# A change to a kernel

A Trainium2 kernel in raw Bass. Each change is traced through the code before it is run; then its result is given, and at the end why.

## The reference

~~~python
import numpy as np
import jax
import jax.numpy as jnp
def _softmax(x, axis=-1):
    return jax.nn.softmax(x, axis=axis)
def _gelu(x):
    return jax.nn.gelu(x, approximate=True)
def _silu(x):
    return jax.nn.silu(x)
def _sigmoid(x):
    return jax.nn.sigmoid(x)
def _layernorm(x, axis=-1, eps=1e-05):
    m = jnp.mean(x, axis=axis, keepdims=True)
    v = jnp.var(x, axis=axis, keepdims=True)
    return (x - m) / jnp.sqrt(v + eps)
def _scatter_add(tgt, idx, src, axis=0):
    return tgt.at[idx].add(src)
def _segment_sum(src, seg, n):
    return jax.ops.segment_sum(src, seg, n)
kernel_name = 'mk_cond_resid_d2_seqx_r4_bf2331'
def setup_inputs(seed: int=0):
    np.random.seed(seed)
    _w = jnp.asarray
    def _rec_inputs():
        import jax
        import jax.numpy as jnp
        _rk = jax.random.key(seed)
        x = 7.22e-05 + 1 * jax.random.normal(jax.random.fold_in(_rk, 1), (8, 256, 1024), jnp.float32)
        _lenS = 256 - jax.random.randint(jax.random.fold_in(_rk, 7), (8,), 0, max(1, 256 // 4) + 1, jnp.int32)
        _lenS2 = 256 - jax.random.randint(jax.random.fold_in(_rk, 8), (8,), 0, max(1, 256 // 4) + 1, jnp.int32)
        condB_coeff = 0.00219231 + 0.0100837 * jax.random.normal(jax.random.fold_in(_rk, 11), (8,), jnp.float32)
        itok_B_2_6 = jax.random.randint(jax.random.fold_in(_rk, 13), (8,), 2, 7, jnp.int32)
        _validS = jnp.arange(256)[None, :] < _lenS[:, None]
        _validS2 = jnp.arange(256)[None, :] < _lenS2[:, None]
        _causal = jnp.tril(jnp.ones((256, 256), dtype=bool))
        mask_Bx4096x4096_ik1 = jnp.where(jnp.ones((8, 1024, 1024), dtype=bool), 1, 0).astype(jnp.int32)
        return (x, condB_coeff, itok_B_2_6, mask_Bx4096x4096_ik1)
    x, condB_coeff, itok_B_2_6, mask_Bx4096x4096_ik1 = _rec_inputs()
    def _L0_cond_setup():
        import jax, jax.numpy as jnp
        import numpy as np
        B, S, D_IN, D_OUT = (4, 128, 1024, 1024)
        key = jax.random.key(seed)
        k1, k2, k3, k4, k5 = jax.random.split(key, 5)
        hidden_states = jax.random.normal(k1, (B, S, D_IN), dtype=jnp.float32)
        W = jax.random.normal(k2, (D_OUT, D_IN), dtype=jnp.float32) * 0.02
        b = jax.random.normal(k3, (D_OUT,), dtype=jnp.float32) * 0.02
        coeff = jax.random.normal(k4, (B,), dtype=jnp.float32) * 0.01
        mask = jax.random.randint(k5, (B, D_IN, D_OUT), 0, 2, dtype=jnp.int32)
        return {'hidden_states': hidden_states, 'W': W, 'b': b, 'coeff': coeff, 'mask': mask}
    _L0_cond_all = _L0_cond_setup()
    _L0_cond_in = {k: v for k, v in _L0_cond_all.items() if k in ('W', 'b')}
    del _L0_cond_all
    def _L1_cond_setup():
        import jax, jax.numpy as jnp
        import numpy as np
        B, N, H, F = (4, 128, 1024, 2752)
        L, R, RANK = (1, 16, 16)
        SCALE = 0.5
        key = jax.random.key(seed)
        ks = jax.random.split(key, 12)
        nrm = lambda k, shape, fan: jax.random.normal(k, shape, jnp.float32) * fan ** (-0.5)
        inp = {'x': jax.random.normal(ks[0], (B, N, H), jnp.float32), 'W_gate': nrm(ks[1], (F, H), H), 'W_up': nrm(ks[2], (F, H), H), 'W_down': nrm(ks[3], (H, F), F), 'A_gate': nrm(ks[4], (L, R, RANK, H), H), 'B_gate': nrm(ks[5], (L, R, F, RANK), RANK), 'A_up': nrm(ks[6], (L, R, RANK, H), H), 'B_up': nrm(ks[7], (L, R, F, RANK), RANK), 'A_down': nrm(ks[8], (L, R, RANK, F), F), 'B_down': nrm(ks[9], (L, R, H, RANK), RANK), 'lora_indices': jax.random.randint(ks[10], (B,), 0, R), 'layer_idx': 0}
        return inp
    _L1_cond_all = _L1_cond_setup()
    _L1_cond_in = {k: v for k, v in _L1_cond_all.items() if k in ('W_gate', 'W_up', 'W_down', 'A_gate', 'B_gate', 'A_up', 'B_up', 'A_down', 'B_down')}
    del _L1_cond_all
    return {'x': x, 'condB_coeff': condB_coeff, 'itok_B_2_6': itok_B_2_6, 'mask_Bx4096x4096_ik1': mask_Bx4096x4096_ik1, 'L0_cond_W': _L0_cond_in['W'], 'L0_cond_b': _L0_cond_in['b'], 'L1_cond_W_gate': _L1_cond_in['W_gate'], 'L1_cond_W_up': _L1_cond_in['W_up'], 'L1_cond_W_down': _L1_cond_in['W_down'], 'L1_cond_A_gate': _L1_cond_in['A_gate'], 'L1_cond_B_gate': _L1_cond_in['B_gate'], 'L1_cond_A_up': _L1_cond_in['A_up'], 'L1_cond_B_up': _L1_cond_in['B_up'], 'L1_cond_A_down': _L1_cond_in['A_down'], 'L1_cond_B_down': _L1_cond_in['B_down']}
def reference(x, condB_coeff, itok_B_2_6, mask_Bx4096x4096_ik1, L0_cond_W, L0_cond_b, L1_cond_W_gate, L1_cond_W_up, L1_cond_W_down, L1_cond_A_gate, L1_cond_B_gate, L1_cond_A_up, L1_cond_B_up, L1_cond_A_down, L1_cond_B_down):
    import jax
    import jax.numpy as jnp
    def _L0_cond_ref(hidden_states, W, b, coeff, mask):
        import jax, jax.numpy as jnp
        import numpy as np
        B, S, D_IN, D_OUT = (4, 128, 1024, 1024)
        output = jnp.einsum('bsi,oi->bso', hidden_states, W) + b
        sign = (2 * mask - 1).astype(hidden_states.dtype)
        diff = jnp.einsum('bsi,bio->bso', hidden_states, sign)
        return output + diff * coeff[:, None, None]
    def _L1_cond_ref(x, W_gate, W_up, W_down, A_gate, B_gate, A_up, B_up, A_down, B_down, lora_indices, layer_idx):
        import jax, jax.numpy as jnp
        import numpy as np
        B, N, H, F = (4, 128, 1024, 2752)
        L, R, RANK = (1, 16, 16)
        SCALE = 0.5
        def lora_add(base, inp, A, B):
            Ab = A[layer_idx][lora_indices]
            Bb = B[layer_idx][lora_indices]
            t = jnp.einsum('bri,bni->bnr', Ab, inp)
            return base + jnp.einsum('bor,bnr->bno', Bb, t) * SCALE
        gate = lora_add(jnp.einsum('bnh,fh->bnf', x, W_gate), x, A_gate, B_gate)
        up = lora_add(jnp.einsum('bnh,fh->bnf', x, W_up), x, A_up, B_up)
        act = jax.nn.silu(gate) * up
        down = lora_add(jnp.einsum('bnf,hf->bnh', act, W_down), act, A_down, B_down)
        return down
    x = x + _L0_cond_ref(x, L0_cond_W, L0_cond_b, condB_coeff, mask_Bx4096x4096_ik1)
    x = x + _L1_cond_ref(x, L1_cond_W_gate, L1_cond_W_up, L1_cond_W_down, L1_cond_A_gate, L1_cond_B_gate, L1_cond_A_up, L1_cond_B_up, L1_cond_A_down, L1_cond_B_down, itok_B_2_6, 0)
    return x
_drawn_inputs = setup_inputs
def setup_inputs(seed=0):
    import zlib
    import numpy as np
    out = dict(_drawn_inputs(seed))
    spreads = {}
    factors = {'L0_cond_b': 2.909}
    for name, (base, spread) in spreads.items():
        noise = np.random.default_rng([zlib.crc32(name.encode()), seed]).standard_normal(out[name].shape)
        drawn = base * np.exp(spread * noise) if base else spread * noise
        out[name] = jnp.asarray(drawn.astype(out[name].dtype))
    for name, factor in factors.items():
        out[name] = (out[name] * factor).astype(out[name].dtype)
    return out
~~~

## The kernel

This version passes the check below. Parts that the changes do not touch are left out, as marked.

~~~python
from contextlib import ExitStack
import numpy as np
import concourse.bass as bass
from concourse import mybir
P = 128
B, S, H, F, ADAPTERS, RANK = 8, 256, 1024, 2752, 16, 16
LORA_SCALE = 0.5
BLOCKS, HALVES = 2, 2
N = HALVES * S
HT = H // P
KQ = HT // 2
FT = -(-F // P)
HALF = F % P
PAIRS = F // P
KP = PAIRS // 2
SEGS, SEGK = 5, 2
HP = HT // 2
assert 2 * HALF == P and FT == PAIRS + 1 and SEGS * SEGK == KP
# ... lines 19 to 30 stand in the diff
OPERANDS = ["b11", "b21", "b22", "t2", "t1", "t3", "t4"]
MOVING = {"p1": "b11", "p5": "t1", "p6": "t2", "p3": "b22", "p7": "t3", "p2": "b21", "p4": "t4",
          "q1": "b11", "q2": "b21", "q3": "b22", "q4": "t2"}
STORED = {MOVING[u]: i for i, u in enumerate(PRODUCTS)}
KP_ENTRIES = ["b12", "b11", "t1", "b22", "b21", "t3", "t2", "t4"]
# ... lines 36 to 39 left out
def pe_order():
    order = [("s", m) for m in range(2 * len(first_stage_order()))]
    for s in range(BLOCKS):
        order += [("g", s, 0, "p1"), ("g", s, 0, "p2")] + [("ta", s, k) for k in range(KQ)]
        order += [("g", s, 0, "p5")] + [("ta", s, k) for k in range(KQ, HT)]
        order += [("g", s, 0, u) for u in FIRST_PRODUCTS[3:]]
        for f in range(1, PAIRS):
            order += [("g", s, f, u) for u in PRODUCTS[:4]] + [("td", s, f - 1)]
# ... lines 48 to 50 left out
        for seg in range(SEGS):
# ... lines 52 to 59 left out
class Plan:
    def __init__(self):
        order = pe_order()
        self.done = {key: i + 1 for i, key in enumerate(order)}
        self.items = [key for key in order if key[0] in ("g", "d", "l")]
        self.index = {key: n for n, key in enumerate(self.items)}
# ... lines 66 to 68 left out
    def next_cells(self, last, is_wide, ring):
        if not is_wide:
            return [(last + 1) % ring]
        first = (last + 2) // 2 * 2 % ring
        return [first, first + 1]
    def place_items(self):
        self.slot, self.slot_free = {}, {}
        cell_user, last = {}, -1
        for key in self.items:
# ... lines 78 to 89 left out
        for key in self.items:
# ... lines 91 to 121 left out
def build(nc, x, mask, coeff, w0, bias, wgu, wgu_half, wd, wd_left, a_gu, a_down, b_gu, b_down, idx, ident, own,
# ... lines 123 to 127 left out
    at, done, slot_of, entry = plan.index, plan.done, plan.slot, plan.entry
# ... lines 129 to 135 left out
    with ExitStack() as ctx:
        def sb(stack, name, shape, dt):
            return stack.enter_context(nc.sbuf_tensor(name, shape, dt))
        def sem(name):
            return ctx.enter_context(nc.semaphore(name))
# ... lines 141 to 144 left out
        bias_sb = sb(ctx, "bias_sb", [P, HT], f32)
# ... lines 146 to 152 left out
        with ExitStack() as first:
            xs = [sb(first, f"xs{s}", [P, HT * 2, 2 * N], f32r) for s in range(BLOCKS)]
            m_raw = sb(first, "m_raw", [P, M_RING, H], f32)
            m_hi = sb(first, "m_hi", [P, S_RING, H], f32r)
            m_lo = sb(first, "m_lo", [P, S_RING, H], f32r)
            w_in = sb(first, "w_in", [P, 2, H], f32)
            x_in = sb(first, "x_in", [P, XIN_RING, N], f32)
            x1_out = sb(first, "x1_out", [P, X1_RING, N], f32)
# ... lines 161 to 164 left out
        with ExitStack() as ring:
# ... lines 166 to 168 left out
            with ExitStack() as gate:
# ... lines 170 to 175 left out
                p1c = sb(gate, "p1c", [P, N], f32)
                p5c = sb(gate, "p5c", [P, N], f32)
                u2c = sb(gate, "u2c", [P, N], f32)
                g1 = sb(gate, "g1", [P, N], f32)
# ... lines 180 to 203 left out
        ps = [ctx.enter_context(nc.psum_tensor(f"ps{i}", [P, N], f32)) for i in range(8)]
# ... lines 205 to 222 left out
        pe_done = sem("pe_done")
        coeff_in, ident_in, late_in, idx_in = sem("coeff_in"), sem("ident_in"), sem("late_in"), sem("idx_in")
        coeffs_ready = sem("coeffs_ready")
        x0_loaded, x_loaded = sems("x0_loaded", 2 * HT), sems("x_loaded", XIN_RING)
        xh_ready, xl_ready = sem("xh_ready"), sem("xl_ready")
        w_loaded, w_ident = sems("w_loaded", 2), sem("w_ident")
        m_loaded = sems("m_loaded", M_RING)
        sign_ready, m_ready, m_hi_ready, m_lo_ready = sem("sign_ready"), sem("m_ready"), sem("m_hi_ready"), sem("m_lo_ready")
        x1_made = sem("x1_made")
        x1_stored = sems("x1_stored", X1_RING)
        fx_loaded = sems("fx_loaded", FX_RING)
        form_t, form_h, form_l = sem("form_t"), sem("form_h"), sem("form_l")
        raw_loaded = sems("raw_loaded", D_RAW)
        s_made, hi_ready, lo_ready = sem("s_made"), sem("hi_ready"), sem("lo_ready")
        a_loaded, ad_loaded, b_loaded = sem("a_loaded"), sem("ad_loaded"), sems("b_loaded", 2)
        lw_h, lw_l = sem("lw_h"), sem("lw_l")
        bw_h, bw_l = sem("bw_h"), sem("bw_l")
        ta_low, ta_sum, ta_own, t_hi, t_top = (sem(n) for n in ("ta_low", "ta_sum", "ta_own", "t_hi", "t_top"))
        t_ready, t_neg_ready = sem("t_ready"), sem("t_neg_ready")
        copied, c_made, silu_made, a_made = sem("copied"), sem("c_made"), sem("silu_made"), sem("a_made")
        tm, ot_h, ot_l = sem("tm"), sem("ot_h"), sem("ot_l")
        ot_stored = sems("ot_stored", OT_RING)
        a21_h, a21_l = sem("a21_h"), sem("a21_l")
        td_low, td_sum, td_pick, td_hi, td_ready = (sem(n) for n in ("td_low", "td_sum", "td_pick", "td_hi", "td_ready"))
# ... lines 247 to 265 stand in the diff
        stored, slot_user = [0] * OT_RING, {}
        for s in range(BLOCKS):
            names = [(s, kp, n) for kp in range(KP) for n in KP_ENTRIES] + [(s, KP, "b12"), (s, KP, "b11")]
            for i, e in enumerate(names):
                slot = (i + 1) % OT_RING
                ot_index[e], ot_slot[e], ot_before[e] = len(ot_index), slot, slot_user.get(slot)
                slot_user[slot] = e
                ot_turn[e] = stored[slot]
                stored[slot] += e[1] < KP and e[2] != "b12"
# ... lines 275 to 279 left out
        def left_bank(h, half):
            return ps[(0, 6, 3)[h % 3] + half]
# ... lines 282 to 306 left out
        def lw_use(key):
            _, s, i = key
# ... lines 309 to 322 left out
        def _(sp):
# ... lines 324 to 419 left out
        def _(pool):
# ... lines 421 to 426 left out
            def load_a_gu(adapter):
                for b in range(4):
                    src = a_gu[ds(adapter[b], 1), :, :].rearrange("a p (m n) -> (a p) m n", m=2)
                    dst = a_in[:, :, :].rearrange("p (h m b) n -> p h m b n", m=2, b=HALVES)[:, b // 2, :, b % 2, :]
# ... lines 431 to 515 left out
        def _(act):
            def copy(o, i):
                return nc.scalar.activation(o, i, ACT.Copy)
            def sign(m):
                s, o, b = chunks[m]
                act.wait_ge(m_loaded[m % M_RING], 16 * (m // M_RING + 1))
                nc.scalar.activation(m_raw[:, m % M_RING, :], m_raw_i[:, m % M_RING, :], ACT.Identity,
                                     bias=ncoeff[:, 4 * s + b:4 * s + b + 1], scale=coeff2[:, 4 * s + b:4 * s + b + 1]
                                     ).then_inc(sign_ready, 1)
            def matrix_hi(m):
                act.wait_ge(m_ready, m + 1)
                if m >= S_RING:
                    act.wait_ge(pe_done, done["s", m - S_RING])
                copy(m_hi[:, m % S_RING, :], m_raw[:, m % M_RING, :]).then_inc(m_hi_ready, 1)
            def x_hi(j):
# ... lines 531 to 538 left out
                    act.wait_ge(x_loaded[n % XIN_RING], 16 * (n // XIN_RING + 1))
                    src = x_in[:, n % XIN_RING, :]
                copy(xs[s][:, 2 * k, h * N:(h + 1) * N], src).then_inc(xh_ready, 1)
            def finish_x1(q):
                s, o, h = tiles1[q]
# ... lines 544 to 550 stand in the diff
                    act.wait_ge(form_t, form_t_count(s, name, k))
                else:
                    n = fx_index[s, (name, k)]
                    act.wait_ge(fx_loaded[n % FX_RING], 16 * (n // FX_RING + 1))
                copy(op_b[:, op_at(name, k, 0), :], fx_ap(s, (name, k))).then_inc(form_h, 1)
            def lora_a(key):
                _, s, i = key
                use = lw_use(key)
                if use >= LW_RING:
                    act.wait_ge(pe_done, done[lw_keys[use - LW_RING]])
                r = use % LW_RING * HALVES
                if key[0] == "ta":
                    act.wait_ge(a_loaded, 16 * 4 * (s + 1))
                    dst = lw[:, r:r + 2, 0:2 * R2].rearrange("p h (m r) -> p h m r", r=RANK)
                    src = a_in[:, :, i * RANK:(i + 1) * RANK].rearrange("p (h m) r -> p h m r", h=HALVES)
                    copy(dst, src).then_inc(lw_h, 1)
                else:
                    act.wait_ge(ad_loaded, 16 * 4 * (s + 1))
                    dst = lw[:, r:r + 2, :].rearrange("p h (b q r) -> p (h b) q r", q=4, r=RANK)
                    src = ad_in[:, :, i * RANK:(i + 1) * RANK]
                    copy(dst[:, :, 0, :], src)
                    copy(dst[:, :, 1, :], src).then_inc(lw_h, 1)
# ... lines 573 to 580 left out
            def prep(key):
                if plan.slot_free[key]:
                    act.wait_ge(pe_done, plan.slot_free[key])
                if key[0] == "l":
                    _, s, h = key
# ... lines 586 to 602 left out
                copy(slot_ap(hi, key), src).then_inc(hi_ready, 1)
            def operand_hi(e, src):
                if ot_before[e]:
                    s, kp, name = ot_before[e]
                    if kp == KP:
                        act.wait_ge(pe_done, last_left(s))
                    elif name in TD_TILE:
                        act.wait_ge(pe_done, done["td", s, 2 * kp + TD_TILE[name]])
                    if ot_turn[e]:
                        act.wait_ge(ot_stored[ot_slot[e]], 16 * ot_turn[e])
                copy(ot[:, 2 * ot_slot[e], :], src).then_inc(ot_h, 1)
            def form_t_gu(s):
                act.wait_ge(pe_done, done["ta", s, HT - 1])
                for n, half in enumerate((1, 0)):
                    low, t = ((u2, a32[:, 0, :]), (g1, g2))[n]
                    copy(low[0:2 * R2, :], ps[6 + half][2 * R2:4 * R2, :]).then_inc(ta_low, 1)
                    act.wait_ge(ta_own, 2 * (2 * s + n + 1))
                    for dst, r in ((t_gate[half], 0), (t_up[half], R2)):
                        copy(dst[R2:2 * R2, :], t[r:r + R2, :]).then_inc(t_hi, 1)
                act.wait_ge(t_ready, 4 * s + 2)
                nc.scalar.activation(t_neg[:, :], t_up[1][:, :], ACT.Copy, scale=-1.0).then_inc(t_neg_ready, 1)
            def store(s, hp, u):
                row, half = {"p3": (0, 1), "p7": (1, 1), "p2": (0, 0), "p4": (1, 0)}[u]
# ... lines 626 to 631 stand in the diff
                    n = HALVES * s + half
                    if n:
                        act.wait_ge(td_ready, 2 * n)
                    for b in range(2):
                        r, cols = 2 * DR * b, slice(b * S, (b + 1) * S)
                        nc.scalar.activation(td_w[r:r + DR, 0, cols], ps[6 + half][r + DR:r + 2 * DR, cols], ACT.Copy,
                                             scale=LORA_SCALE).then_inc(td_low, 1)
                    act.wait_ge(td_sum, 2 * (n + 1))
                    copy(td_h[:, :], td_w[0:DR, 1, :]).then_inc(td_hi, 1)
            def evict(key):
# ... lines 642 to 653 stand in the diff
                    elif u == "p1" and f % 2:
                        act.wait_ge(tm, tm_count(s, f // 2, "t1"))
                        operand_hi((s, f // 2, "t1"), t_sum[:, :])
                    if u == "q1":
                        lora_a(("td", s, PAIRS - 1))
                elif u == "p5":
                    if f:
                        act.wait_ge(c_made, c_count(s, f - 1, "c22"))
                    copy(p5c[:, :], ps[3 * (f % 2) + 1][:, :]).then_inc(copied, 1)
                    if f:
                        lora_a(("td", s, f - 1))
                elif u == "p6":
                    copy(u2c[:, :], ps[3 * (f % 2)][:, :]).then_inc(copied, 1)
                elif u == "p3":
                    act.wait_ge(c_made, c_count(s, f, "c12"))
                    nc.scalar.activation(g2[:, :], g2[:, :], ACT.Silu).then_inc(silu_made, 1)
                elif u == "p7":
                    if f > 1 and f % 2 == 0:
                        for name, src in (("t2", t_sum[:, :]), ("t4", a32[:, 0, :])):
# ... lines 673 to 680 stand in the diff
                    act.wait_ge(a_made, a_count(s, f, 0))
                    operand_hi((s, f // 2, ("b11", "b21")[f % 2]), a32[:, 0, :])
                    lora_b(s, f + 1)
                if u in ("q2", "q4"):
                    half = int(u == "q4")
                    gate, silu = ((g1, u2), (g2, p5c))[half]
                    act.wait_ge(c_made, c_count(s, f, ("c11", "c12")[half]))
                    nc.scalar.activation(silu[HALF:P, :], gate[0:HALF, :], ACT.Silu).then_inc(silu_made, 1)
                    act.wait_ge(a_made, a_count(s, f, half))
                    copy(act21[0:HALF, half * N:(half + 1) * N], a32[0:HALF, 0, :])
                    copy(act_t[0:HALF, half * N:(half + 1) * N], a32[0:HALF, 0, :]).then_inc(a21_h, 1)
                    if u == "q2":
                        lora_a(("td", s, PAIRS))
            act.wait_ge(coeffs_ready, 1)
            nc.scalar.activation(silu_warm[:, :], coeff_sb[:, 0:1], ACT.Silu)
# ... lines 696 to 726 left out
            for key in plan.items:
                if key[0] == "g" and key[2:] == (0, "p1"):
# ... lines 729 to 733 left out
                        form_hi(s, "b11", k)
                    for k in range(2):
                        lora_a(("ta", s, k))
                    for k in range(KQ):
# ... lines 738 to 743 stand in the diff
                if key[0] == "g" and key[2:] == (0, "p1"):
                    for k in range(KQ):
                        form_hi(s, "t1", k)
                if key[0] == "g" and key[2:] == (0, "p2"):
# ... lines 748 to 754 left out
                if key[0] == "g" and key[2:] == (0, "p5"):
                    form_t_gu(s)
                if key[0] == "d" and key[2:] == (0, 0, "p7"):
                    form_t_down(key[1])
                if key[0] == "d" and key[2] == SEGS - 1:
                    late = {"p1": ("p2", 1), "p5": ("p4", 1), "p7": ("p3", 0), "p4": ("p7", 0)}.get(key[4])
# ... lines 761 to 768 left out
        def _(dve):
            def sub(o, a, b):
                return nc.vector.tensor_tensor(o, a, b, ALU.subtract)
            def add(o, a, b):
                return nc.vector.tensor_tensor(o, a, b, ALU.add)
# ... lines 774 to 788 left out
            def x_lo(j):
# ... lines 790 to 792 left out
                cols = slice(h * N, (h + 1) * N)
                sub(xs[s][:, 2 * k + 1, cols], src, xs[s][:, 2 * k, cols]).then_inc(xl_ready, 1)
            def form_make(s, name, k):
# ... lines 796 to 800 left out
                if name == "t1":
                    loaded("t1b")
                    end = sub(own_ap, own_ap, fx_ap(s, ("t1b", k)))
                elif name == "t3":
                    loaded("b22")
                    end = sub(own_ap, fx_ap(s, ("b22", k)), own_ap)
                elif name == "t2":
                    dve.wait_ge(form_t, form_t_count(s, "t3", k))
                    end = add(own_ap, fx_ap(s, ("t3", k)), own_ap)
                else:
                    dve.wait_ge(form_t, form_t_count(s, "t2", k))
                    end = sub(own_ap, own_ap, fx_ap(s, ("t2", k)))
# ... lines 813 to 817 left out
            def lora_a(key):
                _, s, i = key
# ... lines 820 to 838 left out
            def make_first(g):
                if g[0] == "l":
                    return
                first = "sum" if g[0] == "g" and g[2] == PAIRS else "s1"
# ... lines 843 to 879 left out
            def operand_lo(e, src):
                dve.wait_ge(ot_h, ot_index[e] + 1)
                slot = 2 * ot_slot[e]
                sub(ot[:, slot + 1, :], src, ot[:, slot, :]).then_inc(ot_l, 1)
            def form_t_gu(s):
                for n, half in enumerate((1, 0)):
# ... lines 886 to 890 left out
                    for b in range(2):
                        cols = slice(b * S, (b + 1) * S)
# ... lines 893 to 899 left out
            def form_t_down(s):
                for half in range(HALVES):
                    n = HALVES * s + half
                    dve.wait_ge(td_low, 2 * (n + 1))
                    for b in range(2):
                        r, cols = 2 * DR * b, slice(b * S, (b + 1) * S)
# ... lines 906 to 917 left out
            def evict(key):
                _, s, f, u = key
                x_ps, y_ps, z_ps = ps[3 * (f % 2)], ps[3 * (f % 2) + 1], ps[3 * (f % 2) + 2]
# ... lines 921 to 929 left out
                elif u == "p3":
                    dve.wait_ge(pe_done, done[key])
                    dve.wait_ge(copied, copy_count(s, f, "p6"))
                    if f:
                        dve.wait_ge(a_made, a_count(s, f - 1, 0))
                    else:
                        dve.wait_ge(t_ready, 4 * (s + 1))
                    add(g2[:, :], u2c[:, :], y_ps[:, :]).then_inc(c_made, 1)
                elif u == "p7":
                    dve.wait_ge(pe_done, done[key])
                    dve.wait_ge(copied, copy_count(s, f, "p5"))
                    add(u2[:, :], x_ps[:, :], p5c[:, :]).then_inc(c_made, 1)
                    dve.wait_ge(silu_made, silu_count(s, f, 1))
                    dve.wait_ge(c_made, c_count(s, f, "c22"))
                    if f > 1 and f % 2 == 0:
                        dve.wait_ge(ot_l, ot_index[s, kp - 1, "t3"] + 1)
                    mult(odd_or_even(f), g2[:, :], u2[:, :]).then_inc(a_made, 1)
                    if f > 1 and f % 2 == 0:
# ... lines 948 to 961 stand in the diff
                        dve.wait_ge(ot_l, ot_index[s, kp - 1, "t4"] + 1)
                    mult(a32[:, 0, :], g1[:, :], x_ps[:, :]).then_inc(a_made, 1)
                    operand_lo((s, kp, ("b11", "b21")[f % 2]), a32[:, 0, :])
                    dve.wait_ge(a_made, a_count(s, f, 0))
# ... lines 966 to 971 left out
                    elif f < PAIRS - 1:
                        sub(t_sum[:, :], a32[:, 1, :], a32[:, 0, :]).then_inc(tm, 1)
                    lora_b(s, f + 1)
                if u in ("q2", "q4"):
                    half = int(u == "q4")
                    gate, silu, first, second = ((g1, u2, p1c, z_ps), (g2, p5c, p1c, y_ps))[half]
                    dve.wait_ge(pe_done, done[key])
                    dve.wait_ge(copied, copy_count(s, f, "p1"))
                    add(gate[:, :], first[:, :], second[:, :]).then_inc(c_made, 1)
                    dve.wait_ge(c_made, c_count(s, f, ("c11", "c12")[half]))
                    dve.wait_ge(silu_made, silu_count(s, f, half))
                    mult(a32[0:HALF, 0, :], silu[HALF:P, :], gate[HALF:P, :]).then_inc(a_made, 1)
                    dve.wait_ge(a_made, a_count(s, f, half))
                    dve.wait_ge(a21_h, HALVES * s + half + 1)
                    cols = slice(half * N, (half + 1) * N)
                    sub(act21[HALF:P, cols], a32[0:HALF, 0, :], act21[0:HALF, cols]).then_inc(a21_l, 1)
                    if u == "q2":
                        lora_a(("td", s, PAIRS))
            def add_down(key):
                _, s, seg, hp, u = key
# ... lines 992 to 1005 stand in the diff
            def add_left(key):
                _, s, h = key
                dve.wait_ge(pe_done, done[key])
                for half in range(HALVES):
                    dst = acc[:, h, half * N:(half + 1) * N]
                    if h == 0 and half == 0:
                        dve.wait_ge(d_added, d_count(s, 0, HP - 1, "p4"))
                    add(dst, dst, left_bank(h, half)[:, :]).then_inc(left_added, 1)
# ... lines 1014 to 1047 left out
            for key in plan.items:
                if key[0] == "g" and key[2:] == (0, "p1"):
# ... lines 1050 to 1053 left out
                        lora_a(("ta", s, k))
                    for k in range(KQ):
                        form_lo(s, "b21", k)
                    if s:
                        for h in range(HT):
# ... lines 1059 to 1066 stand in the diff
                    prep(plan.items[ready])
                    ready += 1
                if key[0] == "g" and key[2:] == (0, "p1"):
                    form_make(s, "t1", 0)
                    for k in range(1, KQ):
# ... lines 1072 to 1074 left out
                if key[0] == "g" and key[2:] == (0, "p2"):
# ... lines 1076 to 1084 left out
                if key[0] == "g" and key[2:] == (0, "p5"):
                    form_t_gu(s)
                if key[0] == "d" and key[2:] == (0, 0, "p7"):
                    form_t_down(key[1])
        @block.tensor
        def _(pe):
            mm = nc.tensor.matmul
            def mm_new(dst, weight, v, start=False, stop=False):
                return mm(dst, weight, v, start=start, stop=stop)
            def mm_on(dst, weight, v, start=False, stop=False):
                return mm(dst, weight, v, start=False, stop=stop, skip_group_check=True)
# ... lines 1096 to 1105 stand in the diff
                    w = slice(k * P, (k + 1) * P)
                    mm(dst, m_hi[:, slot, w], xs[s][:, 2 * k, cols], start=k == 0, stop=False)
                    mm(dst, m_hi[:, slot, w], xs[s][:, 2 * k + 1, cols], start=False, stop=False)
                    end = mm(dst, m_lo[:, slot, w], xs[s][:, 2 * k, cols], start=False, stop=k == HT - 1)
                end.then_inc(pe_done, 1)
            def gate_up(s, f, u):
# ... lines 1112 to 1118 stand in the diff
                if f > 1:
                    if u in ("p1", "q1"):
# ... lines 1121 to 1129 stand in the diff
                elif u == "p7":
                    pe.wait_ge(copied, copy_count(s, f, "p6"))
                elif u == "p4":
                    pe.wait_ge(c_made, c_count(s, f, "c22"))
                pe.wait_ge(lo_ready, at[key] + 1)
                high, low, name = slot_ap(hi, key), slot_ap(lo, key), MOVING[u]
                loras = {"p3": [(y_ps, b_w[:, 2, :], t_gate[1])], "p7": [(x_ps, b_w[:, 3, :], t_up[1])],
                         "p2": [(z_ps, b_w[:, 0, :], t_gate[0])] if f else [],
                         "p4": [(x_ps, b_w[:, 1, :], t_up[0]), (x_ps, b_w[:, 3, :], t_neg)],
                         "q2": [(z_ps, b_w[:, 0, :], t_gate[0]), (z_ps, b_w[:, 1, :], t_up[0])],
                         "q4": [(y_ps, b_w[:, 2, :], t_gate[1]), (y_ps, b_w[:, 3, :], t_up[1])]}.get(u, [])
                if u == "p4" and f == 0:
                    loras.append((z_ps, b_w[:, 0, :], t_gate[0]))
                for k in range(KQ):
                    if f == 0:
                        pe.wait_ge(form_l, form_count(s, name, k))
                    w, i = slice(k * P, (k + 1) * P), op_at(name, k, 0)
# ... lines 1147 to 1158 left out
                    end = mm_to(dst[:, :], low[:, w], op_b[:, i, :], stop=k == KQ - 1)
                end.then_inc(pe_done, 1)
            def a_gate_up(s, k):
# ... lines 1162 to 1167 left out
                for half in range(HALVES):
                    tiles = [op_at(n, k % KQ, low) for n in names[half] for low in range(2)]
                    for i in tiles:
                        end = mm(ps[6 + half][:, :], lw_ap(("ta", s, k), half), op_b[:, i, :],
                                 start=k == 0 and i == tiles[0], stop=k == HT - 1 and i == tiles[-1])
                end.then_inc(pe_done, 1)
            def a_down_act(s, f):
# ... lines 1175 to 1178 left out
                if f == PAIRS:
                    pe.wait_ge(a21_l, HALVES * (s + 1))
                    for half in range(HALVES):
                        end = mm(ps[6 + half][:, :], lw_ap(key, half), act21[:, half * N:(half + 1) * N],
                                 start=False, stop=True)
                    end.then_inc(pe_done, 1)
# ... lines 1185 to 1187 left out
                for half, name in enumerate((top, low)):
                    slot = 2 * ot_slot[s, f // 2, name]
                    for i in (slot, slot + 1):
                        end = mm(ps[6 + half][:, :], lw_ap(key, half), ot[:, i, :], start=f == 0 and i == slot,
                                 stop=False)
                end.then_inc(pe_done, 1)
            def down(s, seg, hp, u):
                key = ("d", s, seg, hp, u)
# ... lines 1196 to 1217 stand in the diff
                high, low, name = slot_ap(hi, key), slot_ap(lo, key), MOVING[u]
                for kp in range(SEGK):
                    if hp == 0:
                        pe.wait_ge(opd_loaded[opd_sem(seg, name, kp)], 16 * opd_turn(s, seg))
                    w, i = slice(kp * P, (kp + 1) * P), opd_at(seg, name, kp, 0)
                    mm_to(dst[:, :], high[:, w], op_d[:, i, :], start=first and kp == 0)
                    mm_to(dst[:, :], high[:, w], op_d[:, i + 1, :])
                    end = mm_to(dst[:, :], low[:, w], op_d[:, i, :], stop=kp == SEGK - 1)
                end.then_inc(pe_done, 1)
            def left(s, h):
                key = ("l", s, h)
                if h == 0:
                    pe.wait_ge(d_added, d_count(s, 0, HP - 2, "p4"))
                elif h == 1:
                    pe.wait_ge(td_sum, 2 * HALVES * (s + 1))
                elif h == 2:
                    pe.wait_ge(d_added, d_count(s, 0, HP - 1, "p4"))
# ... lines 1235 to 1238 left out
                for half in range(HALVES):
                    dst, i = left_bank(h, half), 2 * ot_slot[s, KP, ("b11", "b12")[half]]
# ... lines 1241 to 1246 left out
                    for b in range(2):
                        cols, v = slice(half * N + b * S, half * N + (b + 1) * S), 2 * half + b
                        end = mm(dst[:, b * S:(b + 1) * S], low[:, v * P:(v + 1) * P], act_t[:, cols], start=False,
# ... lines 1250 to 1258 left out
    def pad_f(a, axis, before=0):
        zeros = np.zeros_like(np.take(a, range(HALF), axis))
        full, half = np.split(a, [F - HALF], axis)
# ... lines 1262 to 1304 left out
~~~

## The check

Each version is built for the chip and then run in the instruction-level simulator with its race detector on. The run must end, and the outputs must be finite and agree with the reference within bounds. A version can fail by a data race, a semaphore race, a deadlock, NaN or inf, wrong values, a read of memory that it has not written, or a refusal by the build. The simulator fills memory that was never written with NaN and refuses most reads of bytes that still belong to an earlier tile. The race detector takes semaphore waits and drains, with what follows from them, as order. Queue order serves between TensorE's matmuls and transposes, except in the row-tile case below; on another engine it does not order a compute instruction's write after an earlier compute instruction's read, whatever the distance. It also counts as data races, when nothing orders them, two engines on one PSUM bank and 32-partition quadrant, reads included; two matmuls from different row tiles of one tiling mode into one bank and quadrant; and two Pool instructions in which different Q7 cores both read or both write the same 16 partitions, the cores being counted from each operand's start partition. A wait on an engine's compute instruction covers its earlier compute instructions. Most reads of SBUF or PSUM bytes last written under another tensor's name are refused, padding included.

## Change 1, to the kernel above

~~~diff
--- before.py
+++ after.py
@@ -19,12 +19,13 @@
 R2 = HALVES * RANK
 TR = 3 * R2
 DR = 2 * RANK
-S_RING, M_RING = 4, 6
+S_RING, M_RING, S_BANKS = 4, 6, 6
 G_RING, D_RING = 4, 8
 D_RAW = 14
 OT_RING, FX_RING, LW_RING, X1_RING, XIN_RING = 3, 6, 2, 3, 2
 PRODUCTS = ["p1", "p5", "p6", "p3", "p7", "p2", "p4"]
 FIRST_PRODUCTS = ["p1", "p2", "p5", "p6", "p3", "p7", "p4"]
+ADDED = ["p5", "p6", "p3", "p7", "p2", "p4"]
 FUSED = ["q1", "q2", "q3", "q4"]
 WEIGHT = {"p1": "a11", "p5": "s1", "p6": "s2", "p3": "s4", "p7": "s3", "p2": "a12", "p4": "a22",
           "q1": "a11", "q2": "a12", "q3": "sum", "q4": "neg"}
@@ -247,19 +248,20 @@
         opd_loaded = sems("opd_loaded", 28)
         acc_loaded, bd_loaded = sems("acc_loaded", HT), sem("bd_loaded")
         d_added, left_added, out_stored = sem("d_added"), sem("left_added"), sems("out_stored", HT)
+        d_seeded = sem("d_seeded")
         def pair_base(s, f, per, fused):
             return s * (PAIRS * per + fused) + per * f
         def c_count(s, f, name):
             if f == PAIRS:
-                return pair_base(s, f, 3, 2) + {"c11": 1, "c12": 2}[name]
-            return pair_base(s, f, 3, 2) + {"c12": 1, "c22": 2, "c11": 3}[name]
+                return pair_base(s, f, 2, 2) + {"c11": 1, "c12": 2}[name]
+            return pair_base(s, f, 2, 2) + {"c12": 1, "c22": 2}[name]
         def copy_count(s, f, name):
             return pair_base(s, f, 3, 1) + {"p1": 1, "p5": 2, "p6": 3}[name]
         def silu_count(s, f, half):
             return pair_base(s, f, 2, 2) + (1 + half if f == PAIRS else 2 - half)
         a_count = silu_count
         def d_count(s, seg, hp, u):
-            return ((s * SEGS + seg) * HP + hp) * 7 + PRODUCTS.index(u) + 1
+            return ((s * SEGS + seg) * HP + hp) * len(ADDED) + ADDED.index(u) + 1
         def left_count(s, h, half):
             return (s * HT + h) * HALVES + half + 1
         ot_index, ot_slot, ot_before, ot_turn = {}, {}, {}, {}
@@ -544,7 +546,7 @@
                 act.wait_ge(pe_done, done["s", 2 * q + 1])
                 if q >= X1_RING:
                     act.wait_ge(x1_stored[q % X1_RING], 16 * (q // X1_RING))
-                nc.scalar.activation(x1_out[:, q % X1_RING, :], ps[q % 4][:, :], ACT.Identity, bias=bias_sb[:, o:o + 1]
+                nc.scalar.activation(x1_out[:, q % X1_RING, :], ps[q % S_BANKS][:, :], ACT.Identity, bias=bias_sb[:, o:o + 1]
                                      ).then_inc(x1_made, 1)
             def form_hi(s, name, k):
                 if name in ("t1", "t3", "t2", "t4"):
@@ -626,6 +628,18 @@
                 h, cols = 2 * hp + row, slice(half * N, (half + 1) * N)
                 act.wait_ge(d_added, d_count(s, SEGS - 1, hp, u))
                 act.dma_start(out[s, h, :, cols], acc[:, h, cols]).then_inc(out_stored[h], 16)
+            def seed_down(key):
+                _, s, seg, hp, u = key
+                n = seg * HP + hp
+                g = s * SEGS * HP + n
+                act.wait_ge(pe_done, done[key])
+                if n == 0:
+                    act.wait_ge(silu_made, silu_count(s, PAIRS - 1, 0))
+                elif n == 1:
+                    act.wait_ge(c_made, c_count(s, PAIRS, "c11"))
+                else:
+                    act.wait_ge(d_added, (g - 2) * len(ADDED) + ADDED.index("p2") + 1)
+                copy(ps[3 * (g % 2) + 2][:, :], ps[3 * (g % 2)][:, :]).then_inc(d_seeded, 1)
             def form_t_down(s):
                 act.wait_ge(pe_done, done["td", s, PAIRS])
                 for half in range(HALVES):
@@ -642,12 +656,14 @@
                 _, s, f, u = key
                 act.wait_ge(pe_done, done[key])
                 if u == "p1" or u == "q1":
-                    if f:
-                        act.wait_ge(c_made, c_count(s, f - 1, "c11"))
-                    elif s:
+                    if u == "p1" and f > 1:
+                        act.wait_ge(silu_made, silu_count(s, f - 2, 0))
+                    elif u == "p1" and s:
+                        act.wait_ge(d_added, d_count(s - 1, SEGS - 1, HP - 1, "p4"))
+                    if f == 0 and s:
                         for h in range(HT):
                             act.wait_ge(out_stored[h], 32 * s)
-                    copy(p1c[:, :], ps[3 * (f % 2)][:, :]).then_inc(copied, 1)
+                    copy(p1c[:, :] if u == "q1" else ps[3 * (f % 2) + 2][:, :], ps[3 * (f % 2)][:, :]).then_inc(copied, 1)
                     if u == "p1" and f > 1 and f % 2 == 0:
                         act.wait_ge(tm, tm_count(s, f // 2 - 1, "t3"))
                         operand_hi((s, f // 2 - 1, "t3"), a32[:, 1, :])
@@ -673,8 +689,13 @@
                             act.wait_ge(tm, tm_count(s, f // 2 - 1, name))
                             operand_hi((s, f // 2 - 1, name), src)
                 elif u == ("p2" if f else "p4"):
-                    act.wait_ge(c_made, c_count(s, f, "c11"))
-                    nc.scalar.activation(g1[:, :], g1[:, :], ACT.Silu).then_inc(silu_made, 1)
+                    if f:
+                        act.wait_ge(a_made, a_count(s, f - 1, 0))
+                    else:
+                        act.wait_ge(t_ready, 4 * (s + 1))
+                    if u == "p4":
+                        act.wait_ge(pe_done, done["g", s, f, "p2"])
+                    nc.scalar.activation(g1[:, :], ps[3 * (f % 2) + 2][:, :], ACT.Silu).then_inc(silu_made, 1)
                     act.wait_ge(a_made, a_count(s, f, 1))
                     operand_hi((s, f // 2, ("b12", "b22")[f % 2]), odd_or_even(f))
                 if u == "p4":
@@ -738,6 +759,8 @@
                         form_hi(s, "b21", k)
                 if key[0] == "g":
                     evict(key)
+                elif key[0] == "d" and key[4] == "p1":
+                    seed_down(key)
                 while ready < len(plan.items) and plan.slot_free[plan.items[ready]] <= done[key]:
                     prep(plan.items[ready])
                     ready += 1
@@ -948,14 +971,10 @@
                         for name, src in (("t2", t_sum[:, :]), ("t4", a32[:, 0, :])):
                             operand_lo((s, kp - 1, name), src)
                 elif u == ("p2" if f else "p4"):
-                    dve.wait_ge(pe_done, done[key])
-                    dve.wait_ge(copied, copy_count(s, f, "p1"))
-                    add(g1[:, :], p1c[:, :], z_ps[:, :]).then_inc(c_made, 1)
                     operand_lo((s, kp, ("b12", "b22")[f % 2]), odd_or_even(f))
                 if u == "p4":
                     dve.wait_ge(pe_done, done[key])
                     dve.wait_ge(silu_made, silu_count(s, f, 0))
-                    dve.wait_ge(c_made, c_count(s, f, "c11"))
                     if f % 2:
                         dve.wait_ge(tm, tm_count(s, kp, "t1"))
                     elif f:
@@ -992,14 +1011,14 @@
                 g = (s * SEGS + seg) * HP + hp
                 x_ps, y_ps, z_ps = ps[3 * (g % 2)], ps[3 * (g % 2) + 1], ps[3 * (g % 2) + 2]
                 bank = {"p5": y_ps, "p3": y_ps, "p2": z_ps}.get(u, x_ps)
-                row, half = {"p1": (0, 0), "p5": (1, 1), "p6": (0, 1), "p3": (0, 1), "p7": (1, 1), "p2": (0, 0),
+                row, half = {"p5": (1, 1), "p6": (0, 1), "p3": (0, 1), "p7": (1, 1), "p2": (0, 0),
                              "p4": (1, 0)}[u]
-                if seg == 0 and u in ("p1", "p5"):
+                if seg == 0 and u in ("p5", "p6"):
                     dve.wait_ge(acc_loaded[2 * hp + row], 16 * (s + 1))
                 dve.wait_ge(pe_done, done[key])
                 if d_count(s, seg, hp, u) > 1:
                     dve.wait_ge(d_added, d_count(s, seg, hp, u) - 1)
-                if (seg, hp, u) == (1, 0, "p1"):
+                if (seg, hp, u) == (1, 0, "p5"):
                     dve.wait_ge(left_added, left_count(s, HT - 1, HALVES - 1))
                 dst = acc[:, 2 * hp + row, half * N:(half + 1) * N]
                 add(dst, dst, bank[:, :]).then_inc(d_added, 1)
@@ -1059,8 +1078,10 @@
                             dve.wait_ge(out_stored[h], 32 * s)
                 if key[0] == "g":
                     evict(key)
+                elif key[0] == "d" and key[4] != "p1":
+                    add_down(key)
                 elif key[0] == "d":
-                    add_down(key)
+                    pass
                 else:
                     add_left(key)
                 while ready < len(plan.items) and plan.slot_free[plan.items[ready]] <= done[key]:
@@ -1096,10 +1117,10 @@
             def stage0(m):
                 s, o, b = chunks[m]
                 q, slot = m // 2, m % S_RING
-                if m % 2 == 0 and q >= 4:
-                    pe.wait_ge(x1_made, q - 3)
+                if m % 2 == 0 and q >= S_BANKS:
+                    pe.wait_ge(x1_made, q - S_BANKS + 1)
                 pe.wait_ge(m_lo_ready, m + 1)
-                cols, dst = slice(b * S, (b + 1) * S), ps[q % 4][:, m % 2 * S:(m % 2 + 1) * S]
+                cols, dst = slice(b * S, (b + 1) * S), ps[q % S_BANKS][:, m % 2 * S:(m % 2 + 1) * S]
                 for k in range(HT):
                     if o == 0 and b % 2 == 0:
                         pe.wait_ge(xl_ready, 2 * HT * s + HT * (b // 2) + k + 1)
@@ -1112,7 +1133,7 @@
                 key = ("g", s, f, u)
                 x_ps, y_ps, z_ps = ps[3 * (f % 2)], ps[3 * (f % 2) + 1], ps[3 * (f % 2) + 2]
                 dst = {"p5": y_ps, "p3": y_ps, "p2": z_ps, "q2": z_ps, "q3": y_ps, "q4": y_ps}.get(u, x_ps)
-                first = u in ("p1", "p5", "p2", "q1", "q2", "q3")
+                first = u in ("p1", "p5", "q1", "q2", "q3")
                 mm_to = mm_new if first else mm_on
                 if u == "p1" and f == 0 and s:
                     pe.wait_ge(d_added, d_count(s - 1, SEGS - 1, HP - 1, "p4"))
@@ -1121,9 +1142,9 @@
                         pe.wait_ge(a_made, a_count(s, f - 2, 0))
                     elif u in ("p5", "q3"):
                         pe.wait_ge(c_made, c_count(s, f - 2, "c12"))
-                    elif u in ("p2", "q2"):
-                        pe.wait_ge(c_made, c_count(s, f - 2, "c11"))
-                if u == "p6":
+                    elif u == "q2":
+                        pe.wait_ge(silu_made, silu_count(s, f - 2, 0))
+                if u in ("p6", "p2"):
                     pe.wait_ge(copied, copy_count(s, f, "p1"))
                 elif u == "p3":
                     pe.wait_ge(copied, copy_count(s, f, "p5"))
@@ -1196,22 +1217,24 @@
                 g = (s * SEGS + seg) * HP + hp
                 x_ps, y_ps, z_ps = ps[3 * (g % 2)], ps[3 * (g % 2) + 1], ps[3 * (g % 2) + 2]
                 dst = {"p5": y_ps, "p3": y_ps, "p2": z_ps}.get(u, x_ps)
-                first = u in ("p1", "p5", "p2")
+                first = u in ("p1", "p5")
                 mm_to = mm_new if first else mm_on
-                if u in ("p6", "p3", "p7", "p4"):
-                    pe.wait_ge(d_added, d_count(s, seg, hp, {"p6": "p1", "p3": "p5", "p7": "p6", "p4": "p7"}[u]))
+                if u in ("p6", "p2"):
+                    pe.wait_ge(d_seeded, g + 1)
+                elif u in ("p3", "p7", "p4"):
+                    pe.wait_ge(d_added, d_count(s, seg, hp, {"p3": "p5", "p7": "p6", "p4": "p7"}[u]))
                 elif g % (SEGS * HP) > 1:
-                    reader = {"p1": "p4", "p5": "p3", "p2": "p2"}[u]
-                    pe.wait_ge(d_added, (g - 2) * 7 + PRODUCTS.index(reader) + 1)
+                    reader = {"p1": "p4", "p5": "p3"}[u]
+                    pe.wait_ge(d_added, (g - 2) * len(ADDED) + ADDED.index(reader) + 1)
                 elif g % (SEGS * HP) == 0:
                     if u == "p1":
                         pe.wait_ge(a_made, a_count(s, PAIRS - 1, 0))
                     else:
-                        pe.wait_ge(c_made, c_count(s, PAIRS - 1, {"p5": "c12", "p2": "c11"}[u]))
+                        pe.wait_ge(c_made, c_count(s, PAIRS - 1, "c12"))
                 elif u == "p1":
                     pe.wait_ge(copied, copy_count(s, PAIRS, "p1"))
                 else:
-                    pe.wait_ge(c_made, c_count(s, PAIRS, {"p5": "c12", "p2": "c11"}[u]))
+                    pe.wait_ge(c_made, c_count(s, PAIRS, "c12"))
                 if (seg, hp, u) == (1, 0, "p1"):
                     pe.wait_ge(left_added, left_count(s, HT - 2, HALVES - 1))
                 pe.wait_ge(lo_ready, at[key] + 1)
~~~

### Trace

Step 1. Hunks in order.
- Constants: `S_BANKS = 6`; `ADDED` omits p1.
- Semaphores: `d_seeded` is new; `c_count` drops to 2 per pair; `d_count` drops to 6 per group.
- ACT `finish_x1` reads `ps[q % S_BANKS]`.
- ACT `seed_down`: copies x bank to z bank, increments `d_seeded`.
- ACT `evict` p1: copies the x bank into `ps[3*(f%2)+2]`, not `p1c` (q1 keeps `p1c`).
- ACT p2/p4: SiLU reads the z bank and writes `g1`.
- ACT loop calls `seed_down`. DVE loses the c11 add and the p1 add.
- `add_down`: first adder of segment 0 is now p5/p6.
- PE `stage0` uses six banks.
- PE `gate_up` and `down`: p2 leaves `first`, so it uses `mm_on`, with new waits.

Step 2. Counts. In a pair, p3 makes c12 (1) and p7 makes c22 (2), matching `{"c12": 1, "c22": 2}`; the fused tile makes c11 (1), c12 (2). For block 1, pair 0, the base is 21*2+2 = 44, which equals the block 0 total. `d_count`: 20 groups of 6 per block; the final p4 of block 0 is 19*6+6 = 120. `store` uses only p2, p4, p3, p7, all in `ADDED`. The counts agree.

Step 3. Stage 0 banks. There are 8 output tiles by 2 halves by 2 blocks, so q runs 0 to 31. At q = 6, PE waits `x1_made >= 1`, the reader of q = 0 in bank 0. At q = 31 (bank 1) it waits 26, which covers q = 25 in bank 1. Banks 6 and 7 are not used here. Last users: bank 2 has q = 26, bank 5 has q = 29, bank 0 has q = 30, bank 1 has q = 31. Reuse is ordered.

Step 4. Is the first seed write ordered after the reading of bank 2 by `finish_x1(26)`? `form_hi` copies follow on ACT and increment `form_h`; DVE makes the low parts, PE waits on `form_l` before p1, and ACT waits `pe_done` for p1 before the copy. A wait on an ACT compute instruction covers its earlier compute instructions, so that read is complete if every `finish_x1` call precedes those copies. The calls themselves are in left-out lines, and nothing printed contradicts this order.

Step 5. Seed races for later pairs. At f = 2, ACT writes bank 2 after `silu_made(s, 0, 0)`, the only reader of that z bank. At f = 20 it waits for f = 18. PE p2 and p6 wait `copied` for p1, so neither writes before the copy has read x and written z. In block 1, f = 0 waits the last p4 of block 0, and f = 1 takes the same `elif` since `s` is 1. In block 0, f = 1 writes bank 5, whose reader q = 29 is covered as in step 4. No race appears.

Step 6. SiLU. For f >= 1, p2 is complete in z when ACT reads it; p4 adds only to x. For f = 0, p4 also puts a LoRA term into z, and the branch runs on p4's `pe_done`. `g1` is free through `a_made(f-1, 0)`, or `t_ready` at f = 0. DVE's multiplication waits `silu_made`. This part holds.

Step 7. Down seeds. Group n = 0 uses bank 2, last read by SiLU of pair 20: `silu_count(s, 20, 0)`. Group n = 1 uses bank 5, read by DVE for c11 of the fused tile. Group n = 2 waits for p2 of group 0: `(g - 2) * 6 + 4 + 1`. PE p6 and p2 wait `d_seeded >= g + 1`. The ACT wait concerns only work two groups earlier, so no cycle shows. `left_bank` uses 0, 1, 6, 7, 3, 4, never 2 or 5.

Step 8. Does p2 actually add to the seed? It is now issued by `mm_on`, with `start=False` on every matmul. On the PSUM page the Trainium skill states that ACT writes neither set nor clear the written-bits; a matmul without the first flag adds where a bit is set and overwrites where it is clear. So each column of the z bank must have its bit set beforehand by an earlier matmul.

For f >= 2 the previous p2 wrote all 512 columns of the same bank, so the bits are set. For down group 0, bank 2 was written by pair 20; for group 1, bank 5 was written by q2 with a start. Later groups inherit these. Block 1 inherits them too.

Step 9. Block 0, f = 0 and f = 1 remain: banks 2 and 5, whose last matmuls came from stage 0. Take q = 26, bank 2. Chunk m = 52 writes columns 0 to 255 with `start=k == 0`, which clears the bank's bits and then sets columns 0 to 255. Chunk m = 53 writes columns 256 to 511, again with `start=k == 0`. The skill's PSUM page says that such a start clears the bits of the whole 2 KiB bank in the written quadrants, whichever bytes it writes. All 128 partitions are written. After m = 53, columns 256 to 511 have bits set and columns 0 to 255 have bits clear, with their data kept.

Bank 5 with q = 29 (m = 58, 59) ends the same way. Does another matmul touch bank 2 before p2 of pair 0? `pe_order` gives p1 (bank 0), then p2 (bank 2); the `ta` items write banks 6 and 7. For pair 1, bank 5 receives no earlier matmul either, since pair 0 uses banks 0 to 2.

Step 10. Consequence for pair 0. ACT copies p1 into all 512 columns of bank 2. The first p2 matmul finds bits clear in columns 0 to 255, overwrites the seed there and sets the bits; later p2 matmuls add to that. Columns 256 to 511 add properly. So c11 in columns 0 to 255 is a12*b21 without a11*b11. Lines inside the k loop are left out, but `mm_on` forces `start=False`, and no printed line sets those bits earlier.

Step 11. Size. Half of the gate's contraction is lost for two of 21 pairs, in one 256-column batch of block 0. SiLU of these values is finite but wrong, and it feeds operands b11 (f = 0) and b21 (f = 1) of the down product. About 128 + 128 of 2752 hidden rows are affected for that batch, a relative disturbance of its down output on the order of a tenth or more. The kernel carries high and low parts to keep near-fp32 accuracy, so such an error is far outside ordinary rounding.

Step 12. Remaining places. ACT writes fp32 to PSUM, which is legal. `p1c` is still written by q1 before q2 and q4 read it. In block 1 its overwrite follows block 0's reads, because ACT's p5 waits for `c_made` of c22 in that block. The accumulator's initial-load wait moves to p5 (row 1) and p6 (row 0), and the `d_added` chain covers later adders.

Step 13. Weighing. Waits and reuse are consistent, so no race or deadlock is expected. The written-bits left by half-bank starts in stage 0 make the first two p2 accumulations of block 0 drop their seed in columns 0 to 255 on every schedule. The forecast is finite but wrong output; the remaining doubt is the size of the error against the unseen bound.

Verdict before the run: it gives wrong values (chance of passing: 10 in 100).

### Result

The version gave wrong values.

~~~text
output 0 (8, 256, 1024): relative error 9.739e-02 (under 2e-2 is asked for); farthest at (0, 249, 527): -6.330104827880859 for -12.511202812194824
~~~

## Trying a fix

Step 9 found it. Output 0's relative error is 9.739e-02 against 2e-2; its farthest point, (0, 249, 527), is batch 0, token 249, inside columns 0 to 255. The second `start=k == 0` of each `stage0` bank must go, so the seeds in banks 2 and 5 find every bit set.

~~~diff
--- before.py
+++ after.py
@@ -1122,11 +1122,12 @@
                 pe.wait_ge(m_lo_ready, m + 1)
                 cols, dst = slice(b * S, (b + 1) * S), ps[q % S_BANKS][:, m % 2 * S:(m % 2 + 1) * S]
+                mm_to = mm_on if m % 2 else mm_new
                 for k in range(HT):
                     if o == 0 and b % 2 == 0:
                         pe.wait_ge(xl_ready, 2 * HT * s + HT * (b // 2) + k + 1)
                     w = slice(k * P, (k + 1) * P)
-                    mm(dst, m_hi[:, slot, w], xs[s][:, 2 * k, cols], start=k == 0, stop=False)
-                    mm(dst, m_hi[:, slot, w], xs[s][:, 2 * k + 1, cols], start=False, stop=False)
-                    end = mm(dst, m_lo[:, slot, w], xs[s][:, 2 * k, cols], start=False, stop=k == HT - 1)
+                    mm_to(dst, m_hi[:, slot, w], xs[s][:, 2 * k, cols], start=k == 0, stop=False)
+                    mm_to(dst, m_hi[:, slot, w], xs[s][:, 2 * k + 1, cols], start=False, stop=False)
+                    end = mm_to(dst, m_lo[:, slot, w], xs[s][:, 2 * k, cols], start=False, stop=k == HT - 1)
                 end.then_inc(pe_done, 1)
             def gate_up(s, f, u):
~~~

The even chunk's start clears the bank and sets columns 0 to 255. The odd chunk finds columns 256 to 511 clear, overwrites on its first matmul and sets them, so all 512 are set before the seeds of pairs 0 and 1. No count, wait or space changes. The risk is a left-out line, such as the LoRA matmuls of p2, or a second fault behind the error; both look less likely than a pass. Chance of passing: 87 in 100.

The patched version passed the check.

The run confirms that the outputs are now within the bound and that the check finds no race or deadlock; the patched version was not run on a chip. The patch cures the fault: `mm_on` ignores the `start` passed to it, so the odd chunk never clears the bank. It adds no wait and gives up no part of the change. The forecast's risk over the LoRA matmuls of p2 concerned left-out lines.

## Why change 1 failed

The rule is the one on the Trainium skill's PSUM page: an ACT write sets no written-bit, and a start clears the bits of the whole 2 KiB bank in the quadrants written. The kernel before the change had the same two starts per bank, but there p2 was in `first` and began its own group, so old bits did not matter. By that page a chip would compute the same wrong sums without an error; not run.

The trace in hindsight. The forecast was right. Steps 8 to 10 decided it. Recounting confirms 44, 120, q = 26 and 29, and m = 52, 53, 58, 59. Step 4 rested on left-out calls of `finish_x1`, as it said, and step 10 on left-out lines of the k loop; the chunk order of `first_stage_order` is also unprinted. Step 13's open doubt, whether the error exceeds the bound, is settled by 9.739e-02 against 2e-2. The patched version changes only the `stage0` matmuls, so its run found no failure in the new waits and seeds.

To carry over. When a matmul group is made to accumulate onto nonzero data that ACT or DVE wrote into PSUM, find the last matmuls in that bank and check, column by column, that they left the written-bit set wherever the group must add: two half-bank groups that each start leave the first half clear.
